# A change to a kernel

A Trainium2 kernel in raw Bass. Each change is traced through the code before it is run; then its result is given, and at the end why.

## The inputs

The reference program's inputs, by name, type and shape:

~~~text
x: float32 [8, 256, 256]
ctx_1024: float32 [8, 256, 256]
g_xattn: float32 [1]
g_ffn: float32 [1]
L0_xattn_Wq: float32 [256, 256]
L0_xattn_Wk: float32 [256, 256]
L0_xattn_Wv: float32 [256, 256]
L0_ffn_clip_x: float32 [1]
L0_ffn_clip_down: float32 [1]
L0_ffn_w_gate: float32 [704, 256]
L0_ffn_w_up: float32 [704, 256]
L0_ffn_w_down: float32 [256, 704]
~~~

## The kernel

This version passes the check below.

~~~python
from contextlib import ExitStack
import concourse.bass as bass
from concourse import mybir
P = 128
F32 = mybir.dt.float32
BF16 = mybir.dt.bfloat16
I16 = mybir.dt.int16
ALU = mybir.AluOpType
ACT = mybir.ActivationFunctionType
AX = mybir.AxisListType
QMAX = 127.0
LN_EPS = 1e-5
MASKED = -1e30
def at_least(engine, sem, value):
    if not isinstance(value, int) or value > 0:
        engine.wait_ge(sem, value)
def wait_alone(engine, sem, value, met):
    if not isinstance(value, int):
        engine.wait_ge(*met)
    engine.wait_ge(sem, value)
def gated_block(nc, x, ctx_in, g_xattn, g_ffn, Wq, Wk, Wv, clip_x, clip_down, w_gate, w_up, w_down, out):
    B, S, D = x.shape
    I = w_gate.shape[0]
    KT = D // P
    QT = S // P
    NT = B * QT
    HALF = B * S // 2
    CH = 512
    FULL = I // P
    REST = I - FULL * P
    SLOTS = FULL + 1
    assert S == 256 and D == 256 and REST == P // 2 and B % 2 == 0 and HALF == 2 * CH
    SCORE_SCALE = float(D) ** -0.5
    x_tiles = x.rearrange("b (t p) d -> p (b t) d", p=P)
    ctx_tiles = ctx_in.rearrange("b (t p) d -> p (b t) d", p=P)
    out_tiles = out.rearrange("b (t p) d -> p (b t) d", p=P).rearrange("p (s c) d -> p s c d", s=2)
    with ExitStack() as stack:
        def sb(name, shape, dt=F32):
            return stack.enter_context(nc.sbuf_tensor(name, shape, dt))
        def sem(name):
            return stack.enter_context(nc.semaphore(name))
        xs = sb("xs", [P, NT, D])
        ctx_nat = [sb(f"ctx_nat{p}", [P, QT, D]) for p in range(2)]
        wq_sb = sb("wq_sb", [P, KT, D])
        wk_sb = sb("wk_sb", [P, KT, D])
        wv_sb = sb("wv_sb", [P, KT, D])
        wgu = sb("wgu", [P, SLOTS, 2, D])
        wd = sb("wd", [P, KT, SLOTS * P])
        scalars = sb("scalars", [P, 4])
        tanh_g = sb("tanh_g", [P, 2])
        exp_clip = sb("exp_clip", [P, 2])
        one_exp = sb("one_exp", [P, 2])
        sig_clip = sb("sig_clip", [P, 2])
        clip_scale = sb("clip_scale", [P, 2])
        ident = sb("ident", [P, P])
        ident_bf = sb("ident_bf", [P, P], BF16)
        causal = sb("causal", [P, P], BF16)
        ones = sb("ones", [P, P])
        minus_half = sb("minus_half", [P, QT])
        a_sb = sb("a_sb", [P, KT, D])
        wvT = sb("wvT", [P, KT, D])
        bn1 = sb("bn1", [P, QT, 6])
        bn2 = sb("bn2", [P, QT, 6])
        mv1 = [sb(f"mv1_{p}", [P, QT, 2]) for p in range(2)]
        mv2 = [sb(f"mv2_{p}", [P, QT, 2]) for p in range(2)]
        var1 = [sb(f"var1_{p}", [P, QT]) for p in range(2)]
        var2 = [sb(f"var2_{p}", [P, QT]) for p in range(2)]
        rstd1 = [sb(f"rstd1_{p}", [P, QT]) for p in range(2)]
        rstd2 = [sb(f"rstd2_{p}", [P, QT]) for p in range(2)]
        xn = [sb(f"xn{p}", [P, QT, D]) for p in range(2)]
        xnT = [sb(f"xnT{p}", [P, KT, S]) for p in range(2)]
        ctxT = [sb(f"ctxT{p}", [P, KT, S]) for p in range(2)]
        uT = [sb(f"uT{p}", [P, KT, S]) for p in range(2)]
        neg_max = [sb(f"neg_max{p}", [P, QT]) for p in range(2)]
        row_sum = [sb(f"row_sum{p}", [P, QT]) for p in range(2)]
        inv_sum = [sb(f"inv_sum{p}", [P, QT]) for p in range(2)]
        probs0 = [sb(f"probs0_{p}", [P, S]) for p in range(2)]
        probs1 = [sb(f"probs1_{p}", [P, P]) for p in range(2)]
        vh = [sb(f"vh{p}", [P, QT, D]) for p in range(2)]
        xn2 = [sb(f"xn2_{p}", [P, QT, D]) for p in range(2)]
        xn2T = sb("xn2T", [P, KT, B * S])
        xmax = sb("xmax", [P, B])
        wmax = sb("wmax", [P, SLOTS, 2])
        wscale = sb("wscale", [P, SLOTS, 2])
        winv = sb("winv", [P, SLOTS, 2])
        wgu_i16 = sb("wgu_i16", [P, 2, 2, D], I16)
        wgu_q = sb("wgu_q", [P, SLOTS, 2, D], BF16)
        wdmax = sb("wdmax", [P, KT])
        wdscale = sb("wdscale", [P, KT])
        wdinv = sb("wdinv", [P, KT])
        wd_i16 = sb("wd_i16", [P, KT, SLOTS * P], I16)
        wd_q = sb("wd_q", [P, KT, SLOTS * P], BF16)
        wguT = sb("wguT", [P, SLOTS, 2, KT, P], BF16)
        wdT = sb("wdT", [P, SLOTS, D], BF16)
        wd_diag = sb("wd_diag", [P, KT, P])
        wd_row = sb("wd_row", [P, D])
        col_max = sb("col_max", [P, 2])
        one_max = sb("one_max", [1, 2])
        act_scale = sb("act_scale", [P, 2])
        act_inv = sb("act_inv", [P, 2])
        gu_scale = sb("gu_scale", [P, SLOTS, 2])
        xq_i16 = sb("xq_i16", [P, KT, B * S], I16)
        xq = sb("xq", [P, KT, B * S], BF16)
        silu = [sb(f"silu{p}", [P, HALF]) for p in range(2)]
        unit_scale = [sb(f"unit_scale{p}", [P, 1]) for p in range(2)]
        hid = sb("hid", [P, 2 * FULL + 1, HALF])
        hmax = sb("hmax", [P, 2 * FULL + 1])
        out_scale = sb("out_scale", [P, D])
        hq_i16 = [sb(f"hq_i16_{p}", [P, 2 * FULL + 1, P], I16) for p in range(2)]
        hq = [sb(f"hq{p}", [P, 2 * FULL + 1, P], BF16) for p in range(2)]
        ffn = [sb(f"ffn{p}", [P, 2, D]) for p in range(2)]
        res = [sb(f"res{p}", [P, 2, D]) for p in range(2)]
        ps = stack.enter_context(nc.psum_tensor("ps", [P, 8, CH], F32))
        XT, CT, U, SC, VH, OUT, X2T, MISC = range(8)
        def bank(n):
            return ps[:, n, :]
        def bank2(n):
            return ps[:, n, :].rearrange("p (t d) -> p t d", t=2)
        qkv_in = sem("qkv_in")
        scalars_in = sem("scalars_in")
        x_in = [sem(f"x_in{p}") for p in range(2)]
        c_in = [sem(f"c_in{p}") for p in range(2)]
        wgu_in = sem("wgu_in")
        wd_in = sem("wd_in")
        zeroed = sem("zeroed")
        consts = sem("consts")
        tanh_done = sem("tanh_done")
        exp_clip_done = sem("exp_clip_done")
        clip_step = sem("clip_step")
        wv_tr = sem("wv_tr")
        a_mm = sem("a_mm")
        wvT_ready = sem("wvT_ready")
        a_ready = sem("a_ready")
        bn1_done = sem("bn1_done")
        mv1_done = sem("mv1_done")
        var1_done = sem("var1_done")
        rstd1_done = sem("rstd1_done")
        xn_ready = sem("xn_ready")
        tr_done = sem("tr_done")
        xnT_ready = sem("xnT_ready")
        ctxT_ready = sem("ctxT_ready")
        u_done = sem("u_done")
        uT_ready = sem("uT_ready")
        scores_done = sem("scores_done")
        max_done = sem("max_done")
        exp_done = sem("exp_done")
        inv_sum_done = sem("inv_sum_done")
        vh_done = sem("vh_done")
        vh_ready = sem("vh_ready")
        attn_done = sem("attn_done")
        x1_done = sem("x1_done")
        bn2_done = sem("bn2_done")
        mv2_done = sem("mv2_done")
        var2_done = sem("var2_done")
        rstd2_done = sem("rstd2_done")
        xn2_ready = sem("xn2_ready")
        tr2_done = sem("tr2_done")
        xn2T_ready = sem("xn2T_ready")
        xmax_done = sem("xmax_done")
        wmax_done = sem("wmax_done")
        wscale_done = sem("wscale_done")
        winv_done = sem("winv_done")
        wint_done = sem("wint_done")
        wgu_q_done = [sem(f"wgu_q_done{p}") for p in range(2)]
        wdmax_done = sem("wdmax_done")
        wdscale_done = sem("wdscale_done")
        wdinv_done = sem("wdinv_done")
        wdint_done = sem("wdint_done")
        wd_q_done = sem("wd_q_done")
        wgu_tr = sem("wgu_tr")
        wguT_ready = sem("wguT_ready")
        wd_tr = sem("wd_tr")
        wdT_ready = sem("wdT_ready")
        wd_diag_done = sem("wd_diag_done")
        wd_row_mm = sem("wd_row_mm")
        wd_row_ready = sem("wd_row_ready")
        col_max_done = sem("col_max_done")
        max_turned = sem("max_turned")
        one_max_done = sem("one_max_done")
        max_spread = sem("max_spread")
        act_scale_done = sem("act_scale_done")
        act_inv_done = sem("act_inv_done")
        gu_scale_done = sem("gu_scale_done")
        xq_int_done = [sem(f"xq_int_done{p}") for p in range(2)]
        xq_ready = sem("xq_ready")
        gate_done = sem("gate_done")
        up_done = sem("up_done")
        silu_done = sem("silu_done")
        unit_scale_done = sem("unit_scale_done")
        hid_done = sem("hid_done")
        hmax_done = sem("hmax_done")
        out_scale_done = sem("out_scale_done")
        hq_int_act = sem("hq_int_act")
        hq_int_dve = sem("hq_int_dve")
        hq_ready = sem("hq_ready")
        down_done = sem("down_done")
        ffn_done = sem("ffn_done")
        res_done = sem("res_done")
        stored = [sem(f"stored{p}") for p in range(2)]
        block = stack.enter_context(nc.Block())
        @block.sync
        def _(sp):
            def load_x(b, j, p):
                at_least(sp, x_in[p], 16 * j)
                sp.dma_start(xs[:, bass.ds(QT * b, QT), :], x_tiles[:, bass.ds(QT * b, QT), :]).then_inc(x_in[p], 16)
            def load_ctx(b, j, p):
                at_least(sp, tr_done, b - 1)
                sp.dma_start(ctx_nat[p][:], ctx_tiles[:, bass.ds(QT * b, QT), :]).then_inc(c_in[p], 16)
            load_x(0, 0, 0)
            sp.dma_start(wk_sb[:], Wk.rearrange("(t p) d -> p t d", p=P)).then_inc(qkv_in, 16)
            load_ctx(0, 0, 0)
            load_x(1, 0, 1)
            load_ctx(1, 0, 1)
            for n, w in enumerate((w_gate, w_up)):
                sp.dma_start(wgu[:, 0:FULL, n, :],
                             w[0:FULL * P, :].rearrange("(t p) d -> p t d", p=P)).then_inc(wgu_in, 16)
                for q in range(2):
                    sp.dma_start(wgu[q * REST:(q + 1) * REST, FULL, n, :], w[FULL * P:I, :]).then_inc(wgu_in, 16)
            with sp.Fori(1, B // 2) as j:
                for p in range(2):
                    load_x(2 * j + p, j, p)
                    load_ctx(2 * j + p, j, p)
            wd_rows = w_down.rearrange("(t p) i -> p t i", p=P)
            sp.dma_start(wd[:, :, 0:I], wd_rows).then_inc(wd_in, 16)
            sp.dma_start(wd[:, :, I:SLOTS * P], wd_rows[:, :, FULL * P:I]).then_inc(wd_in, 16)
            def store(c, k, p):
                sp.wait_ge(res_done, c + 1)
                sp.dma_start(out_tiles[:, :, bass.ds(c, 1), :].rearrange("p s c d -> p s (c d)"),
                             res[p][:]).then_inc(stored[p], 16)
            with sp.Fori(0, 4) as k:
                for p in range(2):
                    store(2 * k + p, k, p)
            for p in range(2):
                sp.wait_ge(stored[p], 16 * 4)
        @block.gpsimd
        def _(pool):
            nc.gpsimd.memset(ident[:], 0.0).then_inc(zeroed, 1)
            nc.gpsimd.memset(causal[:], 0.0).then_inc(zeroed, 1)
            nc.gpsimd.memset(minus_half[:], -0.5).then_inc(consts, 1)
            nc.gpsimd.memset(ones[:], 1.0).then_inc(consts, 1)
            pool.wait_ge(zeroed, 2)
            nc.gpsimd.affine_select(out=ident[:], in_=ident[:], compare_op=ALU.not_equal, fill=1.0, base=0,
                                    pattern=[[-1, P]], channel_multiplier=1).then_inc(consts, 1)
            nc.gpsimd.affine_select(out=causal[:], in_=causal[:], compare_op=ALU.is_ge, fill=MASKED, base=0,
                                    pattern=[[1, P]], channel_multiplier=-1).then_inc(consts, 1)
            pool.wait_ge(consts, 4)
            nc.gpsimd.tensor_copy(ident_bf[:], ident[:]).then_inc(consts, 1)
            def rstd(b, p, var_done, var, dst, done):
                pool.wait_ge(var_done, b + 1)
                nc.gpsimd.tensor_tensor(dst[p][:], var[p][:], minus_half[:], ALU.pow).then_inc(done, 1)
            def weight_ints(s, p):
                pool.wait_ge(wint_done, s + 1)
                nc.gpsimd.tensor_copy(wgu_q[:, bass.ds(s, 1), :, :].rearrange("p s n d -> p (s n d)"),
                                      wgu_i16[:, p, :, :].rearrange("p n d -> p (n d)")).then_inc(wgu_q_done[p], 1)
            rstd(0, 0, var1_done, var1, rstd1, rstd1_done)
            rstd(1, 1, var1_done, var1, rstd1, rstd1_done)
            with pool.Fori(0, B // 2 - 1) as j:
                for p in range(2):
                    b = 2 * j + p
                    rstd(b + 2, p, var1_done, var1, rstd1, rstd1_done)
                    rstd(b, p, var2_done, var2, rstd2, rstd2_done)
                    weight_ints(b, p)
            rstd(B - 2, 0, var2_done, var2, rstd2, rstd2_done)
            pool.wait_ge(wdint_done, KT)
            nc.gpsimd.tensor_copy(wd_q[:], wd_i16[:]).then_inc(wd_q_done, 1)
            rstd(B - 1, 1, var2_done, var2, rstd2, rstd2_done)
            def add_residual(c, k, p):
                pool.wait_ge(ffn_done, c + 1)
                at_least(pool, stored[p], 16 * k)
                x1 = xs[:].rearrange("p (s c) d -> p s c d", s=2)[:, :, bass.ds(c, 1), :]
                nc.gpsimd.tensor_tensor(res[p][:], ffn[p][:], x1.rearrange("p s c d -> p s (c d)"),
                                        ALU.add).then_inc(res_done, 1)
            for p in range(2):
                add_residual(p, 0, p)
            with pool.Fori(1, 4) as k:
                for p in range(2):
                    add_residual(2 * k + p, k, p)
        @block.tensor
        def _(pe):
            def transposes(b, j, p):
                pe.wait_ge(xn_ready, b + 1)
                at_least(pe, xnT_ready, b)
                for e in range(KT):
                    for t in range(QT):
                        nc.tensor.transpose(bank2(XT)[:, e, t * P:(t + 1) * P], xn[p][:, t, e * P:(e + 1) * P],
                                            ident[:])
                pe.wait_ge(c_in[p], 16 * (j + 1))
                at_least(pe, ctxT_ready, b)
                for e in range(KT):
                    for t in range(QT):
                        last = nc.tensor.transpose(bank2(CT)[:, e, t * P:(t + 1) * P],
                                                   ctx_nat[p][:, t, e * P:(e + 1) * P], ident[:])
                last.then_inc(tr_done, 1)
            def project_queries(b, p):
                pe.wait_ge(xnT_ready, b + 1)
                at_least(pe, uT_ready, b)
                for f in range(KT):
                    for e in range(KT):
                        last = nc.tensor.matmul(bank2(U)[:, f, :], a_sb[:, e, f * P:(f + 1) * P], xnT[p][:, e, :],
                                                start=(e == 0), stop=(e == KT - 1))
                last.then_inc(u_done, 1)
            def scores(b, p):
                pe.wait_ge(uT_ready, b + 1)
                pe.wait_ge(ctxT_ready, b + 1)
                at_least(pe, exp_done, b)
                for k, (c0, n) in enumerate(((0, S), (S, P))):
                    for f in range(KT):
                        nc.tensor.matmul(bank(SC)[:, c0:c0 + n], ctxT[p][:, f, k * P:(k + 1) * P],
                                         uT[p][:, f, k * P:S], start=(f == 0), stop=False)
                    last = nc.tensor.matmul(bank(SC)[:, c0:c0 + P], ident_bf[:], causal[:], start=False, stop=True)
                last.then_inc(scores_done, 1)
            def values(b, p):
                pe.wait_ge(ctxT_ready, b + 1)
                at_least(pe, vh_ready, b)
                for k in range(QT):
                    for e in range(KT):
                        last = nc.tensor.matmul(bank2(VH)[:, k, :], ctxT[p][:, e, k * P:(k + 1) * P], wvT[:, e, :],
                                                start=(e == 0), stop=(e == KT - 1))
                last.then_inc(vh_done, 1)
            def attend(b, p):
                pe.wait_ge(exp_done, b + 1)
                pe.wait_ge(vh_ready, b + 1)
                at_least(pe, x1_done, b)
                nc.tensor.matmul(bank2(OUT)[:, 0, :], probs0[p][:, 0:P], vh[p][:, 0, :], start=True, stop=True)
                nc.tensor.matmul(bank2(OUT)[:, 1, :], probs0[p][:, P:S], vh[p][:, 0, :], start=True, stop=False)
                nc.tensor.matmul(bank2(OUT)[:, 1, :], probs1[p][:], vh[p][:, 1, :], start=False,
                                 stop=True).then_inc(attn_done, 1)
            def transposes2(b, p):
                pe.wait_ge(xn2_ready, b + 1)
                at_least(pe, xn2T_ready, b)
                for e in range(KT):
                    for t in range(QT):
                        last = nc.tensor.transpose(bank2(X2T)[:, e, t * P:(t + 1) * P],
                                                   xn2[p][:, t, e * P:(e + 1) * P], ident[:])
                last.then_inc(tr2_done, 1)
            pe.wait_ge(consts, 5)
            pe.wait_ge(qkv_in, 16 * 3)
            for h in range(KT):
                for e in range(KT):
                    last = nc.tensor.transpose(bank2(MISC)[:, e, h * P:(h + 1) * P], wv_sb[:, h, e * P:(e + 1) * P],
                                               ident[:])
            last.then_inc(wv_tr, 1)
            for e in range(KT):
                for h in range(KT):
                    last = nc.tensor.matmul(bank2(U)[:, e, :], wq_sb[:, h, e * P:(e + 1) * P], wk_sb[:, h, :],
                                            start=(h == 0), stop=(h == KT - 1))
            last.then_inc(a_mm, 1)
            transposes(0, 0, 0)
            pe.wait_ge(a_ready, 1)
            project_queries(0, 0)
            scores(0, 0)
            transposes(1, 0, 1)
            pe.wait_ge(wvT_ready, 1)
            values(0, 0)
            project_queries(1, 1)
            with pe.Fori(0, B // 2 - 1) as j:
                for p in range(2):
                    b = 2 * j + p
                    attend(b, p)
                    scores(b + 1, 1 - p)
                    transposes(b + 2, j + 1, p)
                    values(b + 1, 1 - p)
                    project_queries(b + 2, p)
                    transposes2(b, p)
            attend(B - 2, 0)
            scores(B - 1, 1)
            values(B - 1, 1)
            for p in range(2):
                pe.wait_ge(wgu_q_done[p], SLOTS // 2)
            pe.wait_ge(uT_ready, B)
            for n, bk in enumerate((XT, CT, U)):
                view = ps[:, bk, :].bitcast(BF16).rearrange("p (s n k i) -> p s n k i", s=2, n=2, k=KT)
                for s in range(2):
                    for g in range(2):
                        for k in range(KT):
                            last = nc.tensor.transpose(view[:, s, g, k, :],
                                                       wgu_q[:, 2 * n + s, g, k * P:(k + 1) * P], ident_bf[:])
                last.then_inc(wgu_tr, 1)
            transposes2(B - 2, 0)
            attend(B - 1, 1)
            pe.wait_ge(wd_q_done, 1)
            for n, bk in enumerate((SC, MISC)):
                view = ps[:, bk, :].bitcast(BF16)[:, 0:3 * D].rearrange("p (s h) -> p s h", s=3)
                for s in range(3):
                    i0 = (3 * n + s) * P
                    for t in range(KT):
                        last = nc.tensor.transpose(view[:, s, t * P:(t + 1) * P], wd_q[:, t, i0:i0 + P], ident_bf[:])
                last.then_inc(wd_tr, 1)
            pe.wait_ge(wd_diag_done, 1)
            nc.tensor.matmul(bank(VH)[:, 0:D], ones[:], wd_diag[:].rearrange("p t i -> p (t i)"), start=True,
                             stop=True).then_inc(wd_row_mm, 1)
            transposes2(B - 1, 1)
            def spread_max(n, bk):
                pe.wait_ge(col_max_done, n + 1)
                nc.tensor.transpose(ps[0:1, bk, 0:P], col_max[:, n:n + 1], ident[:]).then_inc(max_turned, 1)
                pe.wait_ge(one_max_done, n + 1)
                nc.tensor.matmul(ps[:, bk, P:P + 1], ones[0:1, :], one_max[0:1, n:n + 1], start=True,
                                 stop=True).then_inc(max_spread, 1)
            spread_max(0, OUT)
            pe.wait_ge(wguT_ready, 3)
            pe.wait_ge(wd_row_ready, 1)
            pe.wait_ge(act_scale_done, 1)
            pe.wait_ge(wdT_ready, 2)
            pe.wait_ge(xn2T_ready, B)
            def hidden(i, n, half):
                for g, (free, done) in enumerate(((silu_done, gate_done), (hid_done, up_done))):
                    at_least(pe, free, n - 1)
                    for c in range(2):
                        if isinstance(n, int) and g == 0:
                            pe.wait_ge(xq_ready, 2 * half + c + 1)
                        for k in range(KT):
                            col = (2 * half + c) * CH
                            last = nc.tensor.matmul(
                                bank(4 * half + 2 * g + c),
                                wguT[:, bass.ds(i, 1), g, k, :].rearrange("p s i -> p (s i)"),
                                xq[:, k, col:col + CH], start=(k == 0), stop=(k == KT - 1))
                    last.then_inc(done, 1)
            for half in range(2):
                hidden(0, half, half)
            with pe.Fori(1, FULL) as i:
                for half in range(2):
                    hidden(i, 2 * i + half, half)
            for g, (free, done) in enumerate(((silu_done, gate_done), (hid_done, up_done))):
                pe.wait_ge(free, 2 * FULL - 1)
                for c in range(2):
                    for half in range(2):
                        rows = slice(half * REST, (half + 1) * REST)
                        for k in range(KT):
                            col = (2 * half + c) * CH
                            last = nc.tensor.matmul(ps[rows, 2 * g + c, :], wguT[:, FULL, g, k, rows],
                                                    xq[:, k, col:col + CH], start=(k == 0), stop=(k == KT - 1))
                last.then_inc(done, 1)
            pe.wait_ge(hid_done, 2 * FULL)
            spread_max(1, 7)
            def down(c, p):
                pe.wait_ge(hq_ready, c + 1)
                at_least(pe, ffn_done, c - 1)
                for half in range(2):
                    dst = bank(2 * p + half)[:, 0:D]
                    for i in range(FULL):
                        nc.tensor.matmul(dst, hq[p][:, 2 * i + half, :], wdT[:, i, :], start=(i == 0), stop=False)
                    rows = slice(half * REST, (half + 1) * REST)
                    last = nc.tensor.matmul(dst, hq[p][rows, 2 * FULL, :], wdT[rows, FULL, :], start=False, stop=True)
                last.then_inc(down_done, 1)
            for p in range(2):
                down(p, p)
            with pe.Fori(1, 4) as k:
                for p in range(2):
                    down(2 * k + p, p)
        @block.scalar
        def _(act):
            act.dma_start(wq_sb[:], Wq.rearrange("(t p) d -> p t d", p=P)).then_inc(qkv_in, 16)
            act.dma_start(wv_sb[:], Wv.rearrange("(t p) d -> p t d", p=P)).then_inc(qkv_in, 16)
            for n, s in enumerate((g_xattn, g_ffn, clip_x, clip_down)):
                act.dma_start(scalars[:, n:n + 1], s.rearrange("(a b) -> a b", a=1).to_broadcast([P, 1])).then_inc(
                    scalars_in, 16)
            def xnT_out(b, p):
                act.wait_ge(tr_done, b + 1)
                nc.scalar.copy(xnT[p][:], bank2(XT)).then_inc(xnT_ready, 1)
            def ctxT_out(b, p):
                act.wait_ge(tr_done, b + 1)
                nc.scalar.copy(ctxT[p][:], bank2(CT)).then_inc(ctxT_ready, 1)
            def uT_out(b, p):
                act.wait_ge(u_done, b + 1)
                nc.scalar.copy(uT[p][:], bank2(U)).then_inc(uT_ready, 1)
            def exponentials(b, p):
                act.wait_ge(max_done, b + 1)
                nc.scalar.activation(probs0[p][:], bank(SC)[:, 0:S], ACT.Exp, bias=neg_max[p][:, 0:1],
                                     accum_out=row_sum[p][:, 0:1])
                nc.scalar.activation(probs1[p][:], bank(SC)[:, S:S + P], ACT.Exp, bias=neg_max[p][:, 1:2],
                                     accum_out=row_sum[p][:, 1:2]).then_inc(exp_done, 1)
            def values_out(b, p):
                act.wait_ge(vh_done, b + 1)
                act.wait_ge(inv_sum_done, b + 1)
                for k in range(QT):
                    last = nc.scalar.activation(vh[p][:, k, :], bank2(VH)[:, k, :], ACT.Copy,
                                                scale=inv_sum[p][:, k:k + 1])
                last.then_inc(vh_ready, 1)
            def xn2T_out(b, p):
                wait_alone(act, tr2_done, b + 1, (scalars_in, 16))
                nc.scalar.copy(xn2T[:, :, bass.ds(b * S, S)], bank2(X2T)).then_inc(xn2T_ready, 1)
            def weight_ints(s, j, p):
                act.wait_ge(winv_done, s + 1)
                wait_alone(act, wgu_q_done[p], j, (scalars_in, 16))
                for g in range(2):
                    last = nc.scalar.activation(wgu_i16[:, p, g, :],
                                                wgu[:, bass.ds(s, 1), g, :].rearrange("p s d -> p (s d)"), ACT.Copy,
                                                scale=winv[:, bass.ds(s, 1), g])
                last.then_inc(wint_done, 1)
            act.wait_ge(scalars_in, 16 * 4)
            nc.scalar.activation(tanh_g[:], scalars[:, 0:2], ACT.Tanh).then_inc(tanh_done, 1)
            nc.scalar.activation(exp_clip[:], scalars[:, 2:4], ACT.Exp, scale=-1.0).then_inc(exp_clip_done, 1)
            act.wait_ge(wv_tr, 1)
            act.wait_ge(tanh_done, 1)
            nc.scalar.activation(wvT[:], bank2(MISC), ACT.Copy, scale=tanh_g[:, 0:1]).then_inc(wvT_ready, 1)
            act.wait_ge(a_mm, 1)
            nc.scalar.activation(a_sb[:], bank2(U), ACT.Copy, scale=SCORE_SCALE).then_inc(a_ready, 1)
            xnT_out(0, 0)
            ctxT_out(0, 0)
            uT_out(0, 0)
            xnT_out(1, 1)
            exponentials(0, 0)
            ctxT_out(1, 1)
            values_out(0, 0)
            uT_out(1, 1)
            with act.Fori(0, B // 2 - 1) as j:
                for p in range(2):
                    b = 2 * j + p
                    xnT_out(b + 2, p)
                    exponentials(b + 1, 1 - p)
                    ctxT_out(b + 2, p)
                    values_out(b + 1, 1 - p)
                    uT_out(b + 2, p)
                    xn2T_out(b, p)
                    weight_ints(b, j, p)
            exponentials(B - 1, 1)
            values_out(B - 1, 1)
            act.wait_ge(wdinv_done, 1)
            for t in range(KT):
                nc.scalar.activation(wd_i16[:, t, :], wd[:, t, :], ACT.Copy, scale=wdinv[:, t:t + 1]).then_inc(
                    wdint_done, 1)
            for n, bk in enumerate((XT, CT, U)):
                act.wait_ge(wgu_tr, n + 1)
                nc.scalar.copy(wguT[:, 2 * n:2 * n + 2].rearrange("p s n k i -> p (s n k i)"),
                               ps[:, bk, :].bitcast(BF16)).then_inc(wguT_ready, 1)
            xn2T_out(B - 2, 0)
            for n, bk in enumerate((SC, MISC)):
                act.wait_ge(wd_tr, n + 1)
                nc.scalar.copy(wdT[:, 3 * n:3 * n + 3, :].rearrange("p s h -> p (s h)"),
                               ps[:, bk, :].bitcast(BF16)[:, 0:3 * D]).then_inc(wdT_ready, 1)
            act.wait_ge(wd_row_mm, 1)
            nc.scalar.copy(wd_row[:], bank(VH)[:, 0:D]).then_inc(wd_row_ready, 1)
            xn2T_out(B - 1, 1)
            act.wait_ge(act_inv_done, 1)
            for c in (1, 3):
                act.wait_ge(xn2T_ready, B)
                nc.scalar.activation(xq_i16[:, :, c * CH:(c + 1) * CH], xn2T[:, :, c * CH:(c + 1) * CH], ACT.Copy,
                                     scale=act_inv[:, 0:1]).then_inc(xq_int_done[1], 1)
            def silu_unit(i, n, half):
                nc.scalar.copy(unit_scale[half][:], gu_scale[:, bass.ds(i, 1), 0]).then_inc(unit_scale_done, 1)
                at_least(act, hid_done, n - 1)
                act.wait_ge(gate_done, n + 1)
                act.wait_ge(unit_scale_done, n + 1)
                nc.scalar.activation(silu[half][:], ps[:, 4 * half:4 * half + 2, :].rearrange("p c n -> p (c n)"),
                                     ACT.Silu, scale=unit_scale[half][:]).then_inc(silu_done, 1)
            act.wait_ge(gu_scale_done, 1)
            for half in range(2):
                silu_unit(0, half, half)
            with act.Fori(1, FULL) as i:
                for half in range(2):
                    silu_unit(i, 2 * i + half, half)
            silu_unit(FULL, 2 * FULL, 0)
            act.wait_ge(act_inv_done, 2)
            def hidden_ints(c, p):
                at_least(act, hq_ready, c - 1)
                act.wait_ge(act_inv_done, 2)
                nc.scalar.activation(hq_i16[p][:, 0:ACT_SLOTS, :], hid[:, 0:ACT_SLOTS, bass.ds(c * P, P)], ACT.Copy,
                                     scale=act_inv[:, 1:2]).then_inc(hq_int_act, 1)
            for p in range(2):
                hidden_ints(p, p)
            with act.Fori(1, 4) as k:
                for p in range(2):
                    hidden_ints(2 * k + p, p)
        @block.vector
        def _(dve):
            def stats1(b, j, p):
                wait_alone(dve, x_in[p], 16 * (j + 1), (x_in[p], 16))
                for t in range(QT):
                    last = nc.vector.bn_stats(bn1[:, t, :],
                                              xs[:, bass.ds(QT * b + t, 1), :].rearrange("p t d -> p (t d)"))
                last.then_inc(bn1_done, 1)
            def variance1(b, p):
                for t in range(QT):
                    last = nc.vector.bn_aggr(mv1[p][:, t, :], bn1[:, t, :])
                last.then_inc(mv1_done, 1)
                dve.wait_ge(mv1_done, b + 1)
                nc.vector.tensor_scalar(var1[p][:], mv1[p][:, :, 1], LN_EPS, None, ALU.add).then_inc(var1_done, 1)
            def apply1(b, p):
                dve.wait_ge(rstd1_done, b + 1)
                at_least(dve, tr_done, b - 1)
                for t in range(QT):
                    last = nc.vector.tensor_scalar(xn[p][:, t, :],
                                                   xs[:, bass.ds(QT * b + t, 1), :].rearrange("p t d -> p (t d)"),
                                                   mv1[p][:, t, 0:1], rstd1[p][:, t:t + 1], ALU.subtract, ALU.mult)
                last.then_inc(xn_ready, 1)
            def row_max(b, p):
                dve.wait_ge(scores_done, b + 1)
                nc.vector.tensor_reduce(neg_max[p][:, 0:1], bank(SC)[:, 0:S], AX.X, ALU.max, negate=True)
                nc.vector.tensor_reduce(neg_max[p][:, 1:2], bank(SC)[:, S:S + P], AX.X, ALU.max,
                                        negate=True).then_inc(max_done, 1)
            def invert_sum(b, p):
                dve.wait_ge(exp_done, b + 1)
                nc.vector.reciprocal(inv_sum[p][:], row_sum[p][:]).then_inc(inv_sum_done, 1)
            def residual(b):
                dve.wait_ge(attn_done, b + 1)
                rows = xs[:, bass.ds(QT * b, QT), :]
                nc.vector.tensor_tensor(rows, bank2(OUT), rows, ALU.add).then_inc(x1_done, 1)
            def stats2(b, p):
                for t in range(QT):
                    last = nc.vector.bn_stats(bn2[:, t, :],
                                              xs[:, bass.ds(QT * b + t, 1), :].rearrange("p t d -> p (t d)"))
                last.then_inc(bn2_done, 1)
            def variance2(b, p):
                for t in range(QT):
                    last = nc.vector.bn_aggr(mv2[p][:, t, :], bn2[:, t, :])
                last.then_inc(mv2_done, 1)
                dve.wait_ge(mv2_done, b + 1)
                nc.vector.tensor_scalar(var2[p][:], mv2[p][:, :, 1], LN_EPS, None, ALU.add).then_inc(var2_done, 1)
            def apply2(b, p):
                dve.wait_ge(rstd2_done, b + 1)
                for t in range(QT):
                    last = nc.vector.tensor_scalar(xn2[p][:, t, :],
                                                   xs[:, bass.ds(QT * b + t, 1), :].rearrange("p t d -> p (t d)"),
                                                   mv2[p][:, t, 0:1], rstd2[p][:, t:t + 1], ALU.subtract, ALU.mult)
                last.then_inc(xn2_ready, 1)
            def largest2(b, p):
                dve.wait_ge(xn2_ready, b + 1)
                nc.vector.tensor_reduce(xmax[:, bass.ds(b, 1)], xn2[p][:].rearrange("p t d -> p (t d)"), AX.X,
                                        ALU.max, apply_absolute_value=True).then_inc(xmax_done, 1)
            def weight_scales(s):
                dve.wait_ge(wgu_in, 16 * 6)
                here = (slice(None), bass.ds(s, 1), slice(None))
                nc.vector.tensor_reduce(wmax[here].rearrange("p s n -> p (s n)"),
                                        wgu[:, bass.ds(s, 1), :, :].rearrange("p s n d -> p (s n) d"), AX.X, ALU.max,
                                        apply_absolute_value=True).then_inc(wmax_done, 1)
                dve.wait_ge(wmax_done, s + 1)
                nc.vector.tensor_scalar(wscale[here], wmax[here], 1.0 / QMAX, None, ALU.mult).then_inc(wscale_done, 1)
                dve.wait_ge(wscale_done, s + 1)
                nc.vector.reciprocal(winv[here], wscale[here]).then_inc(winv_done, 1)
            for p in range(2):
                stats1(p, 0, p)
                dve.wait_ge(bn1_done, p + 1)
                variance1(p, p)
                apply1(p, p)
            dve.wait_ge(exp_clip_done, 1)
            nc.vector.tensor_scalar(one_exp[:], exp_clip[:], 1.0, None, ALU.add).then_inc(clip_step, 1)
            dve.wait_ge(clip_step, 1)
            nc.vector.reciprocal(sig_clip[:], one_exp[:]).then_inc(clip_step, 1)
            dve.wait_ge(clip_step, 2)
            nc.vector.tensor_scalar(clip_scale[:], sig_clip[:], 1.0 / QMAX, None, ALU.mult).then_inc(clip_step, 1)
            row_max(0, 0)
            invert_sum(0, 0)
            with dve.Fori(0, B // 2 - 1) as j:
                for p in range(2):
                    b = 2 * j + p
                    stats1(b + 2, j + 1, p)
                    dve.wait_ge(bn1_done, b + 3)
                    residual(b)
                    variance1(b + 2, p)
                    apply1(b + 2, p)
                    dve.wait_ge(x1_done, b + 1)
                    row_max(b + 1, 1 - p)
                    stats2(b, p)
                    dve.wait_ge(bn2_done, b + 1)
                    invert_sum(b + 1, 1 - p)
                    variance2(b, p)
                    apply2(b, p)
                    largest2(b, p)
                    weight_scales(b)
            residual(B - 2)
            dve.wait_ge(x1_done, B - 1)
            row_max(B - 1, 1)
            stats2(B - 2, 0)
            dve.wait_ge(bn2_done, B - 1)
            invert_sum(B - 1, 1)
            variance2(B - 2, 0)
            dve.wait_ge(wd_in, 16 * 2)
            nc.vector.tensor_reduce(wdmax[:], wd[:], AX.X, ALU.max, apply_absolute_value=True).then_inc(wdmax_done, 1)
            dve.wait_ge(wdmax_done, 1)
            nc.vector.tensor_scalar(wdscale[:], wdmax[:], 1.0 / QMAX, None, ALU.mult).then_inc(wdscale_done, 1)
            dve.wait_ge(wdscale_done, 1)
            nc.vector.reciprocal(wdinv[:], wdscale[:]).then_inc(wdinv_done, 1)
            apply2(B - 2, 0)
            largest2(B - 2, 0)
            for t in range(KT):
                last = nc.vector.tensor_scalar(wd_diag[:, t, :], ident[:], wdscale[:, t:t + 1], None, ALU.mult)
            last.then_inc(wd_diag_done, 1)
            residual(B - 1)
            dve.wait_ge(x1_done, B)
            stats2(B - 1, 1)
            dve.wait_ge(bn2_done, B)
            variance2(B - 1, 1)
            apply2(B - 1, 1)
            largest2(B - 1, 1)
            def global_scale(n, bk, parts, parts_done, count):
                dve.wait_ge(parts_done, count)
                nc.vector.tensor_reduce(col_max[:, n:n + 1], parts, AX.X, ALU.max).then_inc(col_max_done, 1)
                dve.wait_ge(max_turned, n + 1)
                nc.vector.tensor_reduce(one_max[0:1, n:n + 1], ps[0:1, bk, 0:P], AX.X, ALU.max).then_inc(
                    one_max_done, 1)
                dve.wait_ge(max_spread, n + 1)
                dve.wait_ge(clip_step, 3)
                nc.vector.tensor_scalar(act_scale[:, n:n + 1], ps[:, bk, P:P + 1], clip_scale[:, n:n + 1], None,
                                        ALU.mult).then_inc(act_scale_done, 1)
                dve.wait_ge(act_scale_done, n + 1)
                nc.vector.reciprocal(act_inv[:, n:n + 1], act_scale[:, n:n + 1]).then_inc(act_inv_done, 1)
            global_scale(0, OUT, xmax[:], xmax_done, B)
            dve.wait_ge(act_inv_done, 1)
            dve.wait_ge(xn2T_ready, B)
            for c in (0, 1, 2, 3):
                cols = (slice(None), slice(None), slice(c * CH, (c + 1) * CH))
                if c % 2 == 0:
                    nc.vector.tensor_scalar(xq_i16[cols], xn2T[cols], act_inv[:, 0:1], None, ALU.mult).then_inc(
                        xq_int_done[0], 1)
                dve.wait_ge(xq_int_done[c % 2], c // 2 + 1)
                nc.vector.tensor_scalar(xq[cols], xq_i16[cols], QMAX, -QMAX - 1, ALU.min, ALU.max).then_inc(
                    xq_ready, 1)
                if c == 0:
                    nc.vector.tensor_scalar(gu_scale[:], wscale[:], act_scale[:, 0:1], None, ALU.mult).then_inc(
                        gu_scale_done, 1)
            def product(i, n, half):
                dve.wait_ge(up_done, n + 1)
                dve.wait_ge(silu_done, n + 1)
                nc.vector.scalar_tensor_tensor(
                    out=hid[:, bass.ds(n, 1), :].rearrange("p s n -> p (s n)"),
                    in0=ps[:, 4 * half + 2:4 * half + 4, :].rearrange("p c n -> p (c n)"),
                    scalar=gu_scale[:, bass.ds(i, 1), 1], in1=silu[half][:], op0=ALU.mult,
                    op1=ALU.mult).then_inc(hid_done, 1)
            def largest_hidden(n):
                dve.wait_ge(hid_done, n + 1)
                nc.vector.tensor_reduce(hmax[:, bass.ds(n, 1)],
                                        hid[:, bass.ds(n, 1), :].rearrange("p s n -> p (s n)"), AX.X, ALU.max,
                                        apply_absolute_value=True).then_inc(hmax_done, 1)
            dve.wait_ge(gu_scale_done, 1)
            product(0, 0, 0)
            product(0, 1, 1)
            largest_hidden(0)
            with dve.Fori(1, FULL) as i:
                for half in range(2):
                    product(i, 2 * i + half, half)
                    largest_hidden(2 * i + half - 1)
            product(FULL, 2 * FULL, 0)
            largest_hidden(2 * FULL - 1)
            largest_hidden(2 * FULL)
            global_scale(1, 7, hmax[:], hmax_done, 2 * FULL + 1)
            dve.wait_ge(wd_row_ready, 1)
            dve.wait_ge(tanh_done, 1)
            nc.vector.tensor_scalar(out_scale[:], wd_row[:], act_scale[:, 1:2], tanh_g[:, 1:2], ALU.mult,
                                    ALU.mult).then_inc(out_scale_done, 1)
            dve.wait_ge(act_inv_done, 2)
            def hidden_ints(c, p):
                at_least(dve, down_done, c - 1)
                nc.vector.tensor_scalar(hq_i16[p][:, ACT_SLOTS:, :], hid[:, ACT_SLOTS:, bass.ds(c * P, P)],
                                        act_inv[:, 1:2], None, ALU.mult).then_inc(hq_int_dve, 1)
                dve.wait_ge(hq_int_dve, c + 1)
                dve.wait_ge(hq_int_act, c + 1)
                nc.vector.tensor_scalar(hq[p][:], hq_i16[p][:], QMAX, -QMAX - 1, ALU.min, ALU.max).then_inc(
                    hq_ready, 1)
            def scale_out(c, p):
                dve.wait_ge(down_done, c + 1)
                at_least(dve, res_done, c - 1)
                for half in range(2):
                    last = nc.vector.tensor_tensor(ffn[p][:, half, :], bank(2 * p + half)[:, 0:D], out_scale[:], ALU.mult)
                last.then_inc(ffn_done, 1)
            dve.wait_ge(out_scale_done, 1)
            hidden_ints(0, 0)
            hidden_ints(1, 1)
            scale_out(0, 0)
            with dve.Fori(1, 4) as k:
                hidden_ints(2 * k, 0)
                scale_out(2 * k - 1, 1)
                hidden_ints(2 * k + 1, 1)
                scale_out(2 * k, 0)
            scale_out(7, 1)
ACT_SLOTS = 7
_INS = ["x", "ctx_1024", "g_xattn", "g_ffn", "L0_xattn_Wq", "L0_xattn_Wk", "L0_xattn_Wv", "L0_ffn_clip_x",
        "L0_ffn_clip_down", "L0_ffn_w_gate", "L0_ffn_w_up", "L0_ffn_w_down"]
def kernel(**inputs):
    import numpy as np
    import concourse.bacc as bacc
    from concourse.bass_utils import run_bass_kernel_spmd
    nc = bacc.Bacc("TRN2", target_bir_lowering=False, num_devices=1)
    arrays, args = {}, []
    for name in _INS:
        a = np.ascontiguousarray(inputs[name])
        arrays[f"in_{name}"] = a
        args.append(nc.dram_tensor(f"in_{name}", a.shape, mybir.dt.from_np(a.dtype), kind="ExternalInput").ap())
    shape = np.shape(inputs["x"])
    out = nc.dram_tensor("out_0", shape, F32, kind="ExternalOutput").ap()
    gated_block(nc, *args, out)
    r = run_bass_kernel_spmd(nc, [arrays], core_ids=[0])
    return r.results[0]["out_0"]
~~~

## The check

Each version is built for the chip and then run in the instruction-level simulator with its race detector on. The run must end, and the outputs must be finite and agree with the reference within bounds. A version can fail by a data race, a semaphore race, a deadlock, NaN or inf, wrong values, a read of memory that it has not written, or a refusal by the build. The simulator fills memory that was never written with NaN and refuses most reads of bytes that still belong to an earlier tile. The race detector takes semaphore waits and drains, with what follows from them, as order. Queue order serves between TensorE's matmuls and transposes, except in the row-tile case below; on another engine it does not order a compute instruction's write after an earlier compute instruction's read, whatever the distance. It also counts as data races, when nothing orders them, two engines on one PSUM bank and 32-partition quadrant, reads included; two matmuls from different row tiles of one tiling mode into one bank and quadrant; and two Pool instructions in which different Q7 cores both read or both write the same 16 partitions, the cores being counted from each operand's start partition. A wait on an engine's compute instruction covers its earlier compute instructions. Most reads of SBUF or PSUM bytes last written under another tensor's name are refused, padding included.

## Change 1, to the kernel above

~~~diff
--- before.py
+++ after.py
@@ -320,14 +320,12 @@
             def attend(b, p):
                 pe.wait_ge(exp_done, b + 1)
                 pe.wait_ge(vh_ready, b + 1)
-                at_least(pe, x1_done, b)
                 nc.tensor.matmul(bank2(OUT)[:, 0, :], probs0[p][:, 0:P], vh[p][:, 0, :], start=True, stop=True)
                 nc.tensor.matmul(bank2(OUT)[:, 1, :], probs0[p][:, P:S], vh[p][:, 0, :], start=True, stop=False)
                 nc.tensor.matmul(bank2(OUT)[:, 1, :], probs1[p][:], vh[p][:, 1, :], start=False,
                                  stop=True).then_inc(attn_done, 1)
             def transposes2(b, p):
                 pe.wait_ge(xn2_ready, b + 1)
-                at_least(pe, xn2T_ready, b)
                 for e in range(KT):
                     for t in range(QT):
                         last = nc.tensor.transpose(bank2(X2T)[:, e, t * P:(t + 1) * P],
@@ -479,9 +477,8 @@
             def xn2T_out(b, p):
                 wait_alone(act, tr2_done, b + 1, (scalars_in, 16))
                 nc.scalar.copy(xn2T[:, :, bass.ds(b * S, S)], bank2(X2T)).then_inc(xn2T_ready, 1)
-            def weight_ints(s, j, p):
+            def weight_ints(s, p):
                 act.wait_ge(winv_done, s + 1)
-                wait_alone(act, wgu_q_done[p], j, (scalars_in, 16))
                 for g in range(2):
                     last = nc.scalar.activation(wgu_i16[:, p, g, :],
                                                 wgu[:, bass.ds(s, 1), g, :].rearrange("p s d -> p (s d)"), ACT.Copy,
@@ -512,7 +509,7 @@
                     values_out(b + 1, 1 - p)
                     uT_out(b + 2, p)
                     xn2T_out(b, p)
-                    weight_ints(b, j, p)
+                    weight_ints(b, p)
             exponentials(B - 1, 1)
             values_out(B - 1, 1)
             act.wait_ge(wdinv_done, 1)
~~~

### Trace

1. Hunks in order.
- `attend`: removes `at_least(pe, x1_done, b)`; touches PSUM bank OUT (5) and x1_done.
- `transposes2`: removes `at_least(pe, xn2T_ready, b)`; touches bank X2T (6) and xn2T_ready.
- ACT `weight_ints`: drops parameter j and the wait on `wgu_q_done[p]`; touches wgu_i16 slot p.
- The one ACT call site becomes `weight_ints(b, p)`.

Sizes: HALF == 2*CH gives B*S = 2048, so B = 8. The wgu_q transposes cover 3*2 slots, so SLOTS = 6 and FULL = 5. The loops over j run B//2-1 = 3 trips, b = 0..5.

2. OUT: can attend(b) write bank 5 while DVE `residual(b-1)` reads it? attend(b) keeps `pe.wait_ge(exp_done, b + 1)`. exponentials(b) waits max_done b+1, posted by row_max(b).
- b=1: DVE trip 0 runs residual(0), `dve.wait_ge(x1_done, b + 1)` = 1, then row_max(1). So exp_done 2 carries residual(0).
- b=4: DVE trip b=3 waits x1_done 4 before row_max(4).
- b=7: the tail has residual(6), `dve.wait_ge(x1_done, B - 1)`, row_max(7); attend(7) waits exp_done 8.

All are closed by the DVE wait on x1_done ahead of row_max. attend(0) has no earlier reader.

3. X2T in the loop: is ACT `xn2T_out(b-1)`, a read of bank 6, finished before transposes2(b)? In trip b, PE runs project_queries(b+2) first, with `pe.wait_ge(xnT_ready, b + 1)` at its own b, that is xnT_ready b+3. That count comes from xnT_out(b+2), at the head of ACT trip b, after xn2T_out(b-1) of trip b-1.
- b=1: xnT_ready 4 follows xn2T_out(0).
- b=5: xnT_ready 8 follows xn2T_out(4).

A wait on an engine's compute instruction covers its earlier compute instructions, so the loop trips close.

4. transposes2(6), after the loop: the reader is xn2T_out(5), at the end of the last ACT trip. uT_ready 8 is posted before it in that trip and does not cover it. xn2_ready 7 comes from apply2(6), which follows `invert_sum(B - 1, 1)`, a wait for exp_done 8. exponentials(7) follows the ACT loop, so it covers xn2T_out(5). Closed.

5. transposes2(7): the reader is xn2T_out(6). On ACT it comes after exponentials(7), values_out(7), the wd_i16 activations and three wguT copies. PE before transposes2(7) runs transposes2(6), attend(7), the wd_q transposes, the wd_diag matmul. Does any wait there lead back to an ACT instruction at or after xn2T_out(6)?
- attend(7): exp_done 8 and vh_ready 8, both before the wguT copies.
- `pe.wait_ge(wd_q_done, 1)`: Pool waits wdint_done 2, posted by ACT before the wguT copies.
- wd_diag_done: DVE, after apply2(6) and largest2(6), from wdscale; no later ACT.
- xn2_ready 8: apply2(7) waits rstd2_done 8, which Pool posts after var2_done 8. DVE reached that through residual(7), attn_done 8. attend(7) on PE needs nothing later from ACT.

The waits on wguT_ready, wd_row_ready and wdT_ready stand after `spread_max(0, OUT)`, thus after transposes2(7). xn2T_out(6) itself waits tr2_done 7, which orders it only after transposes2(6). No chain orders it before transposes2(7).

6. Consequence of step 5: transposes2(7) writes all of bank 6 on four quadrants while `nc.scalar.copy(xn2T[:, :, bass.ds(b * S, S)], bank2(X2T))` for b=6 may still read it. The Trainium skill's PSUM page names a TensorE write and a ScalarE read on one bank and quadrant at once as PSUM_COLLISION. PE could even overwrite batch 6 before it is copied out. A slow ACT queue (three wguT copies of 1024 bf16 columns first) makes the overlap possible, although the DVE path through residual(7) and its statistics takes time. The race detector needs an order, and there is none, whatever the timing.

7. wgu_i16: can ACT weight_ints(s) overwrite slot p before Pool has read slice s-2? ACT keeps `act.wait_ge(winv_done, s + 1)`. DVE weight_scales(s) follows apply2(s), with `dve.wait_ge(rstd2_done, b + 1)`. Pool posts that in trip s, after weight_ints(s-2) and (s-1). For s=2, rstd2_done 3 follows the Pool copy of slice 0; for s=5, rstd2_done 6 follows slice 3. Closed by rstd2_done. The call site matches the new signature.

8. Each touched semaphore is still incremented by one engine alone (wgu_q_done by Pool, the others by DVE or ACT). Removing waits adds no cycle, so no deadlock arises, and with compute instructions of one engine alone incrementing each of these semaphores no semaphore race arises either.

9. Weighing: hunks one and three close through other chains, and the second closes for b = 1..6. At b = 7 bank X2T has an unordered PE write after an ACT read. Wrong values are only schedule dependent; the missing order holds on every schedule. The forecast is a data race on bank X2T.

Verdict before the run: it fails with a data race (chance of passing: 3 in 100).

### Result

The version failed with a data race.

~~~text
PsumBankConflict: PSUM bank conflict (core 0): PE WRITE(ps) and the earlier Activation READ(ps) both use PSUM bank 6, partitions 0-31, and nothing orders them: the earlier instruction is Activation instruction #90 and engine PE is only synchronized with Activation instructions through #86.
Prior Instruction I-829 : ACT TensorCopy wait:S[tr2_done]>=7 out=[dt.float32@xn2T_set+1536:[[4096, 128], [2048, 2], [1, 256]]] in=[dt.float32@ps_set+3072:[[4096, 128], [1, 512]]]  update:S[xn2T_ready]++1
Current Instruction I-482 :  PE Matmult wait:S[xn2_ready]>=8 out=[dt.float32@ps_set+3072:[[4096, 128], [1, 128]]] in=[dt.float32@ident_set:[[128, 128], [1, 128]], dt.float32@xn2_1_set:[[512, 128], [1, 128]]] start_tensor_calc=True stop_tensor_calc=True is_transpose=True tile_size=(128, 128) tile_position=(0, 0) 
~~~

## Trying a fix

Step 5 found this fault: PE I-482 is `transposes2(B - 1, 1)`, Activation #90 (I-829) is `xn2T_out(B - 2, 0)`, both on bank 6. PE needs xn2T_ready 7 there. One wait at that call suffices; the loop trips keep the removal.

~~~diff
--- before.py
+++ after.py
@@ -388,4 +388,5 @@
             nc.tensor.matmul(bank(VH)[:, 0:D], ones[:], wd_diag[:].rearrange("p t i -> p (t i)"), start=True,
                              stop=True).then_inc(wd_row_mm, 1)
+            pe.wait_ge(xn2T_ready, B - 1)
             transposes2(B - 1, 1)
             def spread_max(n, bk):
~~~

The seventh increment of xn2T_ready belongs to the copy of batch 6, so PE now writes bank 6 after that read. No cycle arises: the copy needs tr2_done 7 and the ACT work before it needs wgu_tr 3, all posted by PE earlier. The eighth increment follows tr2_done 8, hence the wait. The remaining risk is a hidden order among the other removals, which steps 2, 3, 4 and 7 close. Chance of passing: 96 in 100.

The patched version passed the check.

The pass confirms that waiting for xn2T_ready 7 at the last call closes the race and that the check finds no second fault behind it; it was not run on a chip. The patch cures the fault. It gives up the change at that one call, where the count equals the deleted line's, and keeps every other removal. Those were tested only together.

## Why change 1 failed

The rule comes from the check: a TensorE write to a PSUM bank and quadrant needs an order after another engine's earlier read there. Before the change, `at_least(pe, xn2T_ready, b)` supplied it at b = 7 by waiting for the count that the copy of batch 6 posts. A chip is exposed too, since nothing stops PE overwriting batch 6. Whether the DVE path named in step 6 usually hides it was not run.

The trace in hindsight. The forecast of a data race on bank X2T was right, and step 5 decided it. The recounts hold: xnT_ready 8 covers `xn2T_out(4)`, exp_done 8 covers `xn2T_out(5)`, and rstd2_done 3 covers Pool's copy of slice 0. The patched version restores one X2T wait, for the last call, and leaves out the OUT and wgu_i16 waits and the X2T waits in the loop and before `transposes2(B - 2, 0)`, so its pass supports steps 2, 3, 4 and 7. No run isolates any of these removals. The timing in step 6 remains not run.

To carry over. When a wait in a helper is removed because other chains cover it in the loop, retrace each call after the loop, where the other engine's order differs: here the last reader stood behind three copies that no wait left before that write covered.
